# A change to a kernel

A Trainium2 kernel in Tile for eight cores. Each change is traced through the code before it is run; then its result is given, and at the end why.

## The inputs

From the reference program:

~~~python
kernel_name = 'mk_conv_attn_hybrid_d2_conv_nchw256_r2_97eb2b'
~~~

The reference program's inputs, by name, type and shape, before any split over the cores:

~~~text
x: bfloat16 [16, 128, 32, 32]
L0_conv_gamma: bfloat16 [128]
L0_conv_beta: bfloat16 [128]
L0_conv_run_mean: bfloat16 [128]
L0_conv_run_var: bfloat16 [128]
L0_conv_qkv_w: bfloat16 [384, 128]
L0_conv_qkv_b: bfloat16 [384]
L0_conv_out_w: bfloat16 [128, 128]
L0_conv_out_b: bfloat16 [128]
L1_attn_kln_weight: bfloat16 [8, 1, 16]
L1_attn_kln_bias: bfloat16 [8, 1, 16]
L1_attn_vln_weight: bfloat16 [8, 1, 16]
L1_attn_vln_bias: bfloat16 [8, 1, 16]
L1_ffn_gate_w: bfloat16 [128, 8]
L1_ffn_gate_b: bfloat16 [8]
L1_ffn_W1: bfloat16 [8, 128, 256]
L1_ffn_b1: bfloat16 [8, 256]
L1_ffn_W2: bfloat16 [8, 256, 128]
L1_ffn_b2: bfloat16 [8, 128]
~~~

## The kernel

This version passes the check below. Lines that stand in the diff are not repeated here, as marked.

~~~python
import concourse.tile as tile
from concourse import mybir, bass
from concourse.masks import make_identity
F32 = mybir.dt.float32
BF = mybir.dt.bfloat16
I32 = mybir.dt.int32
AF = mybir.ActivationFunctionType
# ... lines 8 to 13 stand in the diff
def kernel(tc, ins, outs):
    nc = tc.nc
    x = ins["x"]
    out = outs[0]
    from contextlib import ExitStack
    with ExitStack() as ctx:
# ... lines 20 to 82 stand in the diff
            a = wk.tile(shape, F32, name=nm + "a")
            nc.vector.tensor_scalar(out=sh[:], in0=v.bitcast(I32), scalar1=1, scalar2=None, op0=ALU.logical_shift_right)
            nc.vector.tensor_scalar(out=h[:], in0=v, scalar1=-0.5, scalar2=None, op0=ALU.mult)
            nc.vector.tensor_scalar(out=y.bitcast(I32), in0=sh[:], scalar1=-1.0, scalar2=1597463007.0, op0=ALU.mult, op1=ALU.add)
            for _ in range(2):
                nc.vector.tensor_tensor(out=a[:], in0=y, in1=y, op=ALU.mult)
# ... lines 89 to 146 stand in the diff
            nc.gpsimd.memset(bm[:], 1.0)
            nc.gpsimd.affine_select(out=bm[:], in_=bm[:], compare_op=ALU.is_ge, fill=0.0, base=0,
# ... lines 149 to 182 stand in the diff
            nc.vector.scalar_tensor_tensor(out=t2[:], in0=BVb[:], scalar=1.0 / 1024.0, in1=bmf, op0=ALU.mult, op1=ALU.mult)
            nc.vector.tensor_scalar(out=kWV[:], in0=t1[:], scalar1=kwc, scalar2=None, op0=ALU.mult)
# ... lines 185 to 203 stand in the diff
        C0 = cst.tile([128, 128], F32, name="C0")
        AV = {}
        def attn(b):
            steps = [(qh, kt, p) for qh in range(2) for kt in range(8) for p in range(2)]
            St = {}
            def smm(i):
                qh, kt, p = steps[i]
# ... lines 211 to 218 stand in the diff
            acc = None
            for i, (qh, kt, p) in enumerate(steps):
                if kt == 0 and p == 0:
                    acc = [pA.tile([128, 4, 2, 33], F32, name=f"acc{q}", tag=f"acc{q}") for q in range(2)]
                PT = ptp.tile([128, 2, 512], BF, name="PT")
# ... lines 224 to 229 stand in the diff
                                         start=(kt == 0 and j == 0 and qt == 0), stop=(kt == 7), skip_group_check=True)
                if kt == 7:
                    if p == 0:
                        av = wk.tile([128, 4, 4, 32], BF, name="av")
                        AV[b, qh] = av
                    rc = wk.tile([128, 4, 2, 1], F32, name="rc")
# ... lines 236 to 286 stand in the diff
            nc.gpsimd.tensor_copy(out=RR[b][:, g * 4:(g + 1) * 4], in_=rs[:, 32:36])
            yield
            sd = wk.tile([128, 36], F32, name="sd")
            nc.vector.tensor_tensor(out=sd[:], in0=rs[:], in1=vv[:], op=ALU.mult)
            nc.vector.scalar_tensor_tensor(out=sd[:, 0:32].rearrange("p (k h) -> p k h", k=4),
                                           in0=sd[:, 32:36].unsqueeze(2).to_broadcast([128, 4, 8]), scalar=1e-5,
# ... lines 293 to 308 stand in the diff
            a2 = wk.tile([128, 128], F32, name="a2")
            a3 = wk.tile([128, 128], F32, name="a3")
            sdc = wk.tile([128, 1], F32, name="sdc")
            nc.vector.tensor_copy(out=sdc[:], in_=G[:, 128:129])
            nc.vector.tensor_tensor(out=a1[:], in0=G[:, 0:128], in1=kWV[:], op=ALU.mult)
            nc.vector.scalar_tensor_tensor(out=a2[:], in0=kBV[:], scalar=sdc[:, 0:1], in1=C0[:], op0=ALU.mult, op1=ALU.add)
            nc.vector.tensor_tensor(out=a3[:], in0=Sb[:], in1=bWV[:], op=ALU.mult)
            nc.vector.tensor_tensor(out=a1[:], in0=a1[:], in1=a2[:], op=ALU.add)
            Mb = wk.tile([128, 128], BF, name="Mb")
            nc.vector.tensor_tensor(out=Mb[:], in0=a1[:], in1=a3[:], op=ALU.add)
            yield
# ... lines 320 to 328 stand in the diff
            if g == 0:
                T2B[b] = big.tile([128, 8, 128], BF, name="T2B")
# ... lines 331 to 352 stand in the diff
                nc.vector.bn_aggr(out=mv[:, i, :], in_=st[:, i, :])
            nc.gpsimd.tensor_copy(out=T2B[b][:, g * 4:(g + 1) * 4, :], in_=t2[:])
            vv = wk.tile([128, 4], F32, name="vv2")
            nc.vector.tensor_scalar(out=vv[:], in0=mv[:, :, 1], scalar1=1e-5, scalar2=None, op0=ALU.add)
            r = wk.tile([128, 4], F32, name="r2")
            yield
            rsqrt(r[:], vv[:], [128, 4], "p2")
            u2 = wk.tile([128, 4, 128], BF, name="u2")
            for i in range(4):
                nc.vector.tensor_scalar(out=u2[:, i, :], in0=t2[:, i, :], scalar1=mv[:, i, 0:1], scalar2=r[:, i:i + 1], op0=ALU.subtract, op1=ALU.mult)
            yield
            up = mtile(BF, 512)
            for i in range(4):
                nc.tensor.transpose(up[:, i * 128:(i + 1) * 128], u2[:, i, :], idb[:])
            nc.vector.tensor_copy(out=U2T[b][:, g * 512:(g + 1) * 512], in_=up[:])
            yield
            lp = mtile(F32, 32)
# ... lines 370 to 405 stand in the diff
            nc.vector.reciprocal(out=ex[:], in_=ex[:])
            nc.vector.scalar_tensor_tensor(out=ex[:], in0=th[:], scalar=1.0, in1=ex[:], op0=ALU.add, op1=ALU.mult)
# ... lines 408 to 414 stand in the diff
            cp = mtile(BF, 512)
            for i in range(4):
                nc.tensor.transpose(cp[0:8, i * 128:(i + 1) * 128], cw[:, i, :], idb[:])
# ... lines 418 to 467 stand in the diff
        def drive(main, bg, per):
            n = 0.0
            for _ in main:
                n += per
                while n >= 1:
                    n -= 1
                    next(bg, None)
# ... lines 475 to 483 stand in the diff
        drain(bg)
        drive(a0, p1(0, 0), 0.5)
        a1 = attn(1)
        bg = chain(p1(0, 1), kv(0), p2(0, 0), p2(0, 1))
# ... lines 488 to 498 stand in the diff
~~~

## The check

Each version is built for the chip and then run in the instruction-level simulator with its race detector on. The run must end, and the outputs must be finite and agree with the reference within bounds. A version can fail by a data race, a semaphore race, a deadlock, NaN or inf, wrong values, a read of memory that it has not written, or a refusal by the build. The simulator fills memory that was never written with NaN and refuses most reads of bytes that still belong to an earlier tile. Tile gives a tile its slot at its first write; tiles of one tag take their slots in the order in which the code first writes them, while other ready work may be reordered; a deadlock over slots is found when the kernel is built.

## Change 1, to the kernel above

~~~diff
--- before.py
+++ after.py
@@ -8,6 +8,7 @@
 ALU = mybir.AluOpType
 AX = mybir.AxisListType
 NB = 2
+MANUAL = {mybir.EngineType.PE, mybir.EngineType.Activation, mybir.EngineType.DVE, mybir.EngineType.SP}
 SCALE = 1.0 / (128.0 ** 0.5)
 def input_shard_spec():
     return {"x": (("core_a", "core_b", "hbm"), None, None, None)}
@@ -20,63 +21,69 @@
         cst = ctx.enter_context(tc.tile_pool(name="cst", bufs=1))
         big = ctx.enter_context(tc.tile_pool(name="big", bufs=2))
         wk = ctx.enter_context(tc.tile_pool(name="wk", bufs=2))
-        ptp = ctx.enter_context(tc.tile_pool(name="ptp", bufs=8))
+        ptp = ctx.enter_context(tc.tile_pool(name="ptp", bufs=5))
         pS = ctx.enter_context(tc.tile_pool(name="pS", bufs=2, space=bass.MemoryType.PSUM))
         pA = ctx.enter_context(tc.tile_pool(name="pA", bufs=1, space=bass.MemoryType.PSUM))
+        snd = ctx.enter_context(tc.tile_pool(name="snd", bufs=1))
         dram = ctx.enter_context(tc.tile_pool(name="dram", bufs=2, space=bass.MemoryType.DRAM))
         pM = ctx.enter_context(tc.tile_pool(name="pM", bufs=2, space=bass.MemoryType.PSUM))
+        if MANUAL:
+            ctx.enter_context(tc.manual_schedule(engines=MANUAL))
         def mtile(dt, n):
             return pM.tile([128, n], dt, name="m", tag="m")
-        idf = cst.tile([128, 128], F32, name="idf")
-        make_identity(nc, idf[:])
-        idb = cst.tile([128, 128], BF, name="idb")
-        nc.vector.tensor_copy(out=idb[:], in_=idf[:])
-        ones = cst.tile([128, 128], BF, name="ones")
-        nc.vector.memset(ones[:], 1.0)
-        VR = cst.tile([32, 128], BF, name="VR")
-        nc.vector.memset(VR[:], 0.0)
-        epsc = cst.tile([128, 1], F32, name="epsc")
-        nc.vector.memset(epsc[:], 1e-5)
+        bnp = cst.tile([128, 2], BF, name="bnp")
         Wn = cst.tile([128, 3, 128], BF, name="Wn")
         X = cst.tile([128, NB, 1024], BF, name="X")
-        bnp = cst.tile([128, 4], BF, name="bnp")
+        V1 = cst.tile([5, 128], BF, name="V1")
+        V2 = cst.tile([19, 128], BF, name="V2")
         xv = x[:, :, :, :].rearrange("b c h w -> c b (h w)")
         def colap(name):
             return ins[name][:].rearrange("(c o) -> c o", o=1)
+        def row(tl, r, name):
+            nc.sync.dma_start(out=tl[r:r + 1, :], in_=ins[name][:].rearrange("(o c) -> o c", o=1))
         with nc.allow_non_contiguous_dma(reason="per-channel parameters"):
-            nc.sync.dma_start(out=bnp[:, 3:4], in_=colap("L0_conv_run_var"))
-            nc.scalar.dma_start(out=Wn[:], in_=ins["L0_conv_qkv_w"][:, :].rearrange("(j p) c -> p j c", p=128))
-            nc.sync.dma_start(out=bnp[:, 0:1], in_=colap("L0_conv_gamma"))
-            nc.scalar.dma_start(out=X[:, 0, 0:512], in_=xv[:, 0, 0:512])
-            nc.sync.dma_start(out=X[:, 0, 512:1024], in_=xv[:, 0, 512:1024])
-            nc.sync.dma_start(out=bnp[:, 1:2], in_=colap("L0_conv_beta"))
-            nc.scalar.dma_start(out=bnp[:, 2:3], in_=colap("L0_conv_run_mean"))
-        def row(name, r):
-            nc.sync.dma_start(out=VR[r:r + 1, :], in_=ins[name][:].rearrange("(o c) -> o c", o=1))
+            nc.sync.dma_start(out=bnp[:, 0:1], in_=colap("L0_conv_run_var"))
+            nc.scalar.dma_start(out=bnp[:, 1:2], in_=colap("L0_conv_gamma"))
+        nc.sync.dma_start(out=Wn[:], in_=ins["L0_conv_qkv_w"][:, :].rearrange("(j p) c -> p j c", p=128))
+        nc.scalar.dma_start(out=X[:, 0, 0:512], in_=xv[:, 0, 0:512])
+        row(V1, 0, "L0_conv_run_mean")
+        row(V1, 1, "L0_conv_beta")
         nc.sync.dma_start(
-            out=VR[9:12, :].rearrange("t (h d) -> t h d", h=4),
+            out=V1[2:5, :].rearrange("t (h d) -> t h d", h=4),
             in_=ins["L0_conv_qkv_b"][:].rearrange("(h t d) -> t h d", h=4, t=3))
-        row("L0_conv_out_b", 4)
-        for nm, r in (("L1_attn_kln_weight", 5), ("L1_attn_kln_bias", 6)):
-            nc.sync.dma_start(out=VR[r:r + 1, :], in_=ins[nm][:, :, :].rearrange("h o d -> o (h d)"))
-        nc.sync.dma_start(out=VR[12:28, :], in_=ins["L1_ffn_b1"][:, :].rearrange("e (c p) -> (e c) p", p=128))
+        nc.sync.dma_start(out=X[:, 0, 512:1024], in_=xv[:, 0, 512:1024])
+        idb = cst.tile([128, 128], BF, name="idb")
+        make_identity(nc, idb[:])
+        ones = cst.tile([128, 128], BF, name="ones")
+        epsc = cst.tile([128, 1], F32, name="epsc")
+        nc.vector.memset(epsc[:], 1e-5)
+        nc.vector.memset(ones[:], 1.0)
+        QZ = {}
+        for b in range(NB):
+            QZ[b] = big.tile([128, 4, 1024], BF, name="QZ")
+            nc.gpsimd.memset(QZ[b][:], 0.0)
+        row(V2, 0, "L0_conv_out_b")
+        for nm, r in (("L1_attn_kln_weight", 1), ("L1_attn_kln_bias", 2)):
+            nc.sync.dma_start(out=V2[r:r + 1, :], in_=ins[nm][:, :, :].rearrange("h o d -> o (h d)"))
+        nc.sync.dma_start(out=V2[3:19, :], in_=ins["L1_ffn_b1"][:, :].rearrange("e (c p) -> (e c) p", p=128))
         nc.sync.dma_start(out=X[:, 1, :], in_=xv[:, 1, :])
         OWn = cst.tile([128, 128], BF, name="OWn")
-        nc.sync.dma_start(out=OWn[:], in_=ins["L0_conv_out_w"][:, :])
         WVb = cst.tile([128, 128], BF, name="WVb")
-        nc.sync.dma_start(out=WVb[:], in_=ins["L1_attn_vln_weight"][:, :, :].rearrange("h o d -> o (h d)").to_broadcast([128, 128]))
         BVb = cst.tile([128, 128], BF, name="BVb")
-        nc.sync.dma_start(out=BVb[:], in_=ins["L1_attn_vln_bias"][:, :, :].rearrange("h o d -> o (h d)").to_broadcast([128, 128]))
         GW = cst.tile([128, 8], BF, name="GW")
-        nc.sync.dma_start(out=GW[:], in_=ins["L1_ffn_gate_w"][:, :])
         GBb = cst.tile([128, 8], BF, name="GBb")
-        nc.sync.dma_start(out=GBb[:], in_=ins["L1_ffn_gate_b"][:].rearrange("(o c) -> o c", o=1).to_broadcast([128, 8]))
         B2 = cst.tile([8, 128], BF, name="B2")
-        nc.sync.dma_start(out=B2[:], in_=ins["L1_ffn_b2"][:, :])
         W1 = cst.tile([128, 8, 256], BF, name="W1")
-        nc.sync.dma_start(out=W1[:], in_=ins["L1_ffn_W1"][:, :, :].rearrange("e d h -> d e h"))
         W2 = cst.tile([128, 8, 2, 128], BF, name="W2")
-        nc.sync.dma_start(out=W2[:], in_=ins["L1_ffn_W2"][:, :, :].rearrange("e (c p) d -> p e c d", p=128))
+        def late_loads():
+            nc.sync.dma_start(out=OWn[:], in_=ins["L0_conv_out_w"][:, :])
+            nc.sync.dma_start(out=WVb[:], in_=ins["L1_attn_vln_weight"][:, :, :].rearrange("h o d -> o (h d)").to_broadcast([128, 128]))
+            nc.sync.dma_start(out=BVb[:], in_=ins["L1_attn_vln_bias"][:, :, :].rearrange("h o d -> o (h d)").to_broadcast([128, 128]))
+            nc.sync.dma_start(out=GW[:], in_=ins["L1_ffn_gate_w"][:, :])
+            nc.sync.dma_start(out=GBb[:], in_=ins["L1_ffn_gate_b"][:].rearrange("(o c) -> o c", o=1).to_broadcast([128, 8]))
+            nc.sync.dma_start(out=B2[:], in_=ins["L1_ffn_b2"][:, :])
+            nc.sync.dma_start(out=W1[:], in_=ins["L1_ffn_W1"][:, :, :].rearrange("e d h -> d e h"))
+            nc.sync.dma_start(out=W2[:], in_=ins["L1_ffn_W2"][:, :, :].rearrange("e (c p) d -> p e c d", p=128))
         def rsqrt(y, v, shape, nm):
             sh = wk.tile(shape, I32, name=nm + "s")
             h = wk.tile(shape, F32, name=nm + "h")
@@ -89,58 +96,99 @@
                 nc.vector.tensor_tensor(out=a[:], in0=a[:], in1=h[:], op=ALU.mult)
                 nc.vector.scalar_tensor_tensor(out=y, in0=a[:], scalar=1.5, in1=y, op0=ALU.add, op1=ALU.mult)
         sdv = cst.tile([128, 1], F32, name="sdv")
-        nc.scalar.activation(sdv[:], bnp[:, 3:4], AF.Sqrt, bias=epsc[:, 0:1])
+        warm = cst.tile([128, 1], F32, name="warm")
+        nc.scalar.activation(warm[:], epsc[:], AF.Sqrt)
+        nc.scalar.activation(sdv[:], bnp[:, 0:1], AF.Sqrt, bias=epsc[:, 0:1])
+        nc.scalar.activation(warm[:], epsc[:], AF.Exp)
         nc.vector.reciprocal(out=sdv[:], in_=sdv[:])
         sg = cst.tile([128, 1], F32, name="sg")
-        nc.vector.tensor_tensor(out=sg[:], in0=sdv[:], in1=bnp[:, 0:1], op=ALU.mult)
-        tb0 = cst.tile([128, 1], F32, name="tb0")
-        nc.vector.tensor_tensor(out=tb0[:], in0=sg[:], in1=bnp[:, 2:3], op=ALU.mult)
-        tb = cst.tile([128, 1], BF, name="tb")
-        nc.vector.tensor_tensor(out=tb[:], in0=bnp[:, 1:2], in1=tb0[:], op=ALU.subtract)
+        nc.vector.tensor_tensor(out=sg[:], in0=sdv[:], in1=bnp[:, 1:2], op=ALU.mult)
         wps = mtile(BF, 384)
         for j in range(3):
             nc.tensor.transpose(wps[:, j * 128:(j + 1) * 128], Wn[:, j, :], idb[:])
         wview = wps[:].rearrange("c (h t d) -> c t h d", h=4, t=3)
         WTs = cst.tile([128, 3, 128], BF, name="WTs")
         WTu = cst.tile([128, 3, 128], BF, name="WTu")
-        for t in (0, 2):
-            nc.vector.tensor_copy(out=WTu[:, t, :].rearrange("c (h d) -> c h d", h=4), in_=wview[:, t])
-        for t in (1, 0, 2):
+        for t in (1, 0):
             nc.vector.tensor_scalar(out=WTs[:, t, :].rearrange("c (h d) -> c h d", h=4), in0=wview[:, t], scalar1=sg[:, 0:1], scalar2=None, op0=ALU.mult)
-        vps = mtile(BF, 32)
-        nc.tensor.transpose(vps[:], VR[:], idb[0:32, 0:32])
-        cols = cst.tile([128, 32], F32, name="cols")
-        nc.vector.tensor_copy(out=cols[:], in_=vps[:])
-        bps = mtile(F32, 4)
-        for t in (0, 2):
-            nc.tensor.matmul(bps[:, t:t + 1], WTu[:, t, :], tb[:], start=True, stop=True)
+        nc.vector.tensor_copy(out=WTu[:, 0, :].rearrange("c (h d) -> c h d", h=4), in_=wview[:, 0])
         bq = cst.tile([128, 3], F32, name="bq")
-        for t in (0, 2):
-            nc.vector.tensor_tensor(out=bq[:, t:t + 1], in0=bps[:, t:t + 1], in1=cols[:, 9 + t:10 + t], op=ALU.add)
+        cols = cst.tile([128, 5], F32, name="cols")
+        cols2 = cst.tile([128, 19], F32, name="cols2")
         QT, KT, VA = {}, {}, {}
-        def qkv(b):
+        def kmm(b, ck):
+            p = mtile(F32, 512)
+            nc.tensor.matmul(p[:], WTs[:, 1, :], X[:, b, ck * 512:(ck + 1) * 512], start=True, stop=True)
+            return p
+        def qkv_tiles(b):
             QT[b] = big.tile([128, 1024], BF, name="QT")
             KT[b] = big.tile([128, 1024], BF, name="KT")
             VA[b] = big.tile([128, 8, 4, 33], BF, name="VA")
             nc.gpsimd.memset(VA[b][:, :, :, 32:33], 1.0)
-            def kq(t, ck):
-                p = mtile(F32, 512)
-                nc.tensor.matmul(p[:], WTs[:, t, :], X[:, b, ck * 512:(ck + 1) * 512], start=True, stop=True)
-                if t == 1:
-                    nc.vector.tensor_copy(out=KT[b][:, ck * 512:(ck + 1) * 512], in_=p[:])
-                elif b == 0:
-                    nc.scalar.activation(QT[b][:, ck * 512:(ck + 1) * 512], p[:], AF.Identity, bias=bq[:, 0:1])
-                else:
-                    nc.vector.tensor_scalar(out=QT[b][:, ck * 512:(ck + 1) * 512], in0=p[:], scalar1=bq[:, 0:1], scalar2=None, op0=ALU.add)
-            def vv(g):
-                p = mtile(F32, 512)
-                for i in range(4):
-                    kt = g * 4 + i
-                    nc.tensor.matmul(p[:, i * 128:(i + 1) * 128], X[:, b, kt * 128:(kt + 1) * 128], WTs[:, 2, :], start=True, stop=True)
-                nc.vector.tensor_copy(out=VA[b][:, g * 4:(g + 1) * 4, :, 0:32],
-                                      in_=p[:].rearrange("p (k h d) -> p k h d", k=4, h=4))
-            for f, a in ((kq, (1, 0)), (kq, (0, 0)), (vv, (0,)), (kq, (1, 1)), (vv, (1,)), (kq, (0, 1))):
-                f(*a)
+        def kev(b, ck, p):
+            nc.vector.tensor_copy(out=KT[b][:, ck * 512:(ck + 1) * 512], in_=p[:])
+        def qmm(b, ck):
+            p = mtile(F32, 512)
+            nc.tensor.matmul(p[:], WTs[:, 0, :], X[:, b, ck * 512:(ck + 1) * 512], start=True, stop=True)
+            return p
+        def qev(b, ck, p, act):
+            c = slice(ck * 512, (ck + 1) * 512)
+            if act:
+                nc.scalar.activation(QT[b][:, c], p[:], AF.Identity, bias=bq[:, 0:1])
+            else:
+                nc.vector.tensor_scalar(out=QT[b][:, c], in0=p[:], scalar1=bq[:, 0:1], scalar2=None, op0=ALU.add)
+            for h in range(4):
+                nc.sync.dma_start(out=QZ[b][32 * h:32 * h + 32, h, c], in_=QT[b][32 * h:32 * h + 32, c])
+        def vv_(b, g):
+            p = mtile(F32, 512)
+            for i in range(4):
+                kt = g * 4 + i
+                nc.tensor.matmul(p[:, i * 128:(i + 1) * 128], X[:, b, kt * 128:(kt + 1) * 128], WTs[:, 2, :], start=True, stop=True)
+            nc.vector.tensor_copy(out=VA[b][:, g * 4:(g + 1) * 4, :, 0:32],
+                                  in_=p[:].rearrange("p (k h d) -> p k h d", k=4, h=4))
+        qkv_tiles(0)
+        kp = kmm(0, 0)
+        nc.scalar.activation(KT[0][:, 0:128], kp[:, 0:128], AF.Identity)
+        vps = pA.tile([128, 8], BF, name="vps", tag="acc0")
+        nc.tensor.transpose(vps[:, 0:5], V1[:], idb[0:5, 0:5])
+        nc.vector.tensor_copy(out=cols[:], in_=vps[:, 0:5])
+        tb0 = cst.tile([128, 1], F32, name="tb0")
+        nc.vector.tensor_tensor(out=tb0[:], in0=sg[:], in1=cols[:, 0:1], op=ALU.mult)
+        tb = cst.tile([128, 1], BF, name="tb")
+        nc.vector.tensor_tensor(out=tb[:], in0=cols[:, 1:2], in1=tb0[:], op=ALU.subtract)
+        bps = pA.tile([128, 4], F32, name="bps", tag="acc1")
+        nc.tensor.matmul(bps[:, 0:1], WTu[:, 0, :], tb[:], start=True, stop=True)
+        nc.vector.tensor_tensor(out=bq[:, 0:1], in0=bps[:, 0:1], in1=cols[:, 2:3], op=ALU.add)
+        nc.scalar.activation(KT[0][:, 128:512], kp[:, 128:512], AF.Identity)
+        for t, dst in ((2, WTs), (2, WTu)):
+            if dst is WTs:
+                nc.vector.tensor_scalar(out=dst[:, t, :].rearrange("c (h d) -> c h d", h=4), in0=wview[:, t], scalar1=sg[:, 0:1], scalar2=None, op0=ALU.mult)
+            else:
+                nc.vector.tensor_copy(out=dst[:, t, :].rearrange("c (h d) -> c h d", h=4), in_=wview[:, t])
+        qp = qmm(0, 0)
+        qev(0, 0, qp, True)
+        late_loads()
+        def qkv_rest0():
+            vv_(0, 0)
+            yield
+            kp = kmm(0, 1)
+            kev(0, 1, kp)
+            yield
+            vv_(0, 1)
+            yield
+            qp = qmm(0, 1)
+            qev(0, 1, qp, False)
+            yield
+        def qkv1():
+            qkv_tiles(1)
+            for ck in range(2):
+                kp = kmm(1, ck)
+                yield
+                kev(1, ck, kp)
+                qp = qmm(1, ck)
+                yield
+                qev(1, ck, qp, False)
+                vv_(1, ck)
                 yield
         K = {}
         def consts():
@@ -149,34 +197,32 @@
                                     pattern=[[-16, 8], [0, 16]], channel_multiplier=1)
             nc.gpsimd.affine_select(out=bm[:], in_=bm[:], compare_op=ALU.is_ge, fill=0.0, base=15,
                                     pattern=[[16, 8], [0, 16]], channel_multiplier=-1)
-            nc.gpsimd.iota(rev[:], pattern=[[-1, 8]], base=8, channel_multiplier=0, allow_small_or_imprecise_dtypes=True)
-            nc.gpsimd.memset(zero[:], 0.0)
-            nc.vector.tensor_scalar(out=Cm[:], in0=idf[:], scalar1=-1.0 / 128.0, scalar2=None, op0=ALU.add)
-            nc.vector.scalar_tensor_tensor(out=Cg[:], in0=bmf, scalar=-1.0 / 16.0, in1=idf[:], op0=ALU.mult, op1=ALU.add)
-            nc.vector.tensor_copy(out=RX[:, 0:128], in_=idf[:])
-            nc.vector.tensor_copy(out=RX[:, 128:256], in_=Cg[:])
-            yield
-            p = mtile(BF, 128)
-            nc.tensor.transpose(p[:], OWn[:], idb[:])
-            nc.vector.tensor_copy(out=RW[:, 0:128], in_=p[:])
-            p = mtile(F32, 256)
-            nc.tensor.matmul(p[:, 0:128], OWn[:], Cg[:], start=True, stop=True)
-            nc.tensor.matmul(p[:, 128:256], Cm[:], OWn[:], start=True, stop=True)
-            nc.vector.tensor_copy(out=RW[:, 128:256], in_=p[:, 0:128])
-            nc.vector.tensor_copy(out=COW[:], in_=p[:, 128:256])
-            yield
+            yield
+            nc.vector.tensor_scalar(out=Cm[:], in0=idb[:], scalar1=-1.0 / 128.0, scalar2=None, op0=ALU.add)
+            nc.vector.scalar_tensor_tensor(out=RXd[:, 0:128], in0=bmf, scalar=-1.0 / 16.0, in1=idb[:], op0=ALU.mult, op1=ALU.add)
+            nc.vector.tensor_scalar(out=RXd[:, 128:136], in0=bm[:, :, 0], scalar1=0.25, scalar2=-1.0 / 32.0, op0=ALU.mult, op1=ALU.add)
+            p = mtile(BF, 256)
+            nc.tensor.transpose(p[:, 0:128], OWn[:], idb[:])
+            nc.tensor.transpose(p[:, 128:147], V2[:], idb[0:19, 0:19])
+            nc.vector.tensor_copy(out=RWt[:], in_=p[:, 0:128])
+            nc.vector.tensor_copy(out=cols2[:], in_=p[:, 128:147])
+            yield
+            p = mtile(F32, 272)
+            nc.tensor.matmul(p[:, 0:136], OWn[:], RXd[:], start=True, stop=True)
+            nc.tensor.matmul(p[:, 136:264], Cm[:], OWn[:], start=True, stop=True)
+            nc.tensor.matmul(p[:, 264:265], WTu[:, 2, :], tb[:], start=True, stop=True)
+            nc.vector.tensor_copy(out=RWd[:], in_=p[:, 0:136])
+            nc.vector.tensor_copy(out=COW[:], in_=p[:, 136:264])
             bvc = cst.tile([128, 1], BF, name="bvc")
-            nc.vector.tensor_copy(out=bvc[:], in_=bq[:, 2:3])
+            nc.vector.tensor_tensor(out=bvc[:], in0=p[:, 264:265], in1=cols[:, 4:5], op=ALU.add)
+            yield
             p = mtile(F32, 4)
-            nc.tensor.matmul(p[:, 0:1], RW[:, 0:128], bvc[:], start=True, stop=True)
+            nc.tensor.matmul(p[:, 0:1], RWt[:], bvc[:], start=True, stop=True)
             obc = cst.tile([128, 1], F32, name="obc")
-            nc.vector.tensor_tensor(out=obc[:], in0=p[:, 0:1], in1=cols[:, 4:5], op=ALU.add)
+            nc.vector.tensor_tensor(out=obc[:], in0=p[:, 0:1], in1=cols2[:, 0:1], op=ALU.add)
             nc.vector.tensor_scalar(out=OBC[:], in0=ones[:], scalar1=obc[:, 0:1], scalar2=None, op0=ALU.mult)
-            p = mtile(F32, 256)
-            nc.tensor.matmul(p[:], OBC[:], RX[:], start=True, stop=True)
-            nc.vector.tensor_copy(out=OB[:], in_=p[:])
-            yield
-            kwc, kbc = cols[:, 5:6], cols[:, 6:7]
+            yield
+            kwc, kbc = cols2[:, 1:2], cols2[:, 2:3]
             t1 = cst.tile([128, 128], F32, name="cst1")
             t2 = cst.tile([128, 128], F32, name="cst2")
             nc.vector.scalar_tensor_tensor(out=t1[:], in0=WVb[:], scalar=1.0 / 1024.0, in1=bmf, op0=ALU.mult, op1=ALU.mult)
@@ -185,19 +231,16 @@
             nc.vector.tensor_scalar(out=bWV[:], in0=t1[:], scalar1=kbc, scalar2=None, op0=ALU.mult)
             nc.vector.tensor_scalar(out=kBV[:], in0=t2[:], scalar1=kwc, scalar2=None, op0=ALU.mult)
             nc.vector.tensor_scalar(out=t2[:], in0=t2[:], scalar1=kbc, scalar2=1024.0, op0=ALU.mult, op1=ALU.mult)
-            nc.vector.tensor_tensor(out=C0[:], in0=t2[:], in1=idf[:], op=ALU.add)
+            nc.vector.tensor_tensor(out=C0[:], in0=t2[:], in1=idb[:], op=ALU.add)
             yield
         bm = cst.tile([128, 8, 16], F32, name="bm")
         bmf = bm[:].rearrange("p h d -> p (h d)")
-        rev = cst.tile([128, 8], F32, name="rev")
-        zero = cst.tile([128, 8], F32, name="zero")
         Cm = cst.tile([128, 128], BF, name="Cm")
-        Cg = cst.tile([128, 128], BF, name="Cg")
-        RX = cst.tile([128, 256], BF, name="RX")
-        RW = cst.tile([128, 256], BF, name="RW")
+        RXd = cst.tile([128, 136], BF, name="RXd")
+        RWd = cst.tile([128, 136], BF, name="RWd")
+        RWt = cst.tile([128, 128], BF, name="RWt")
         COW = cst.tile([128, 128], BF, name="COW")
         OBC = cst.tile([128, 128], BF, name="OBC")
-        OB = cst.tile([128, 256], F32, name="OB")
         kWV = cst.tile([128, 128], F32, name="kWV")
         bWV = cst.tile([128, 128], F32, name="bWV")
         kBV = cst.tile([128, 128], F32, name="kBV")
@@ -211,8 +254,12 @@
                 S = pS.tile([128, 2, 512], F32, name="S", tag="S")
                 for j in range(2):
                     h = 2 * p + j
-                    nc.tensor.matmul(S[:, j, :], KT[b][32 * h:32 * h + 32, kt * 128:(kt + 1) * 128],
-                                     QT[b][32 * h:32 * h + 32, qh * 512:(qh + 1) * 512], start=True, stop=True)
+                    if b == 0 and i < 8:
+                        nc.tensor.matmul(S[:, j, :], KT[b][32 * h:32 * h + 32, kt * 128:(kt + 1) * 128],
+                                         QT[b][32 * h:32 * h + 32, qh * 512:(qh + 1) * 512], start=True, stop=True)
+                    else:
+                        nc.tensor.matmul(S[:, j, :], KT[b][:, kt * 128:(kt + 1) * 128],
+                                         QZ[b][:, h, qh * 512:(qh + 1) * 512], start=True, stop=True)
                 St[i] = S
             smm(0)
             smm(1)
@@ -224,6 +271,7 @@
                 nc.scalar.activation(PT[:], St.pop(i)[:], AF.Exp, scale=SCALE)
                 if i + 2 < len(steps):
                     smm(i + 2)
+                yield
                 for j in range(2):
                     for qt in range(4):
                         nc.tensor.matmul(acc[p][:, qt, j, :], PT[:, j, qt * 128:(qt + 1) * 128], VA[b][:, kt, 2 * p + j, :],
@@ -236,51 +284,49 @@
                     nc.vector.reciprocal(out=rc[:], in_=acc[p][:, :, :, 32:33])
                     nc.vector.tensor_tensor(out=av[:, :, 2 * p:2 * p + 2, :], in0=acc[p][:, :, :, 0:32],
                                             in1=rc[:].to_broadcast([128, 4, 2, 32]), op=ALU.mult)
-                yield
-        AVT, TF, NN, RR = {}, {}, {}, {}
+        AVT, NN, RR, XT, AT = {}, {}, {}, {}, {}
         T2B, U2T, CWT, CWB = {}, {}, {}, {}
         def p1(b, g):
             if g == 0:
                 AVT[b] = big.tile([128, 1024], BF, name="AVT")
-                TF[b] = big.tile([128, 8, 128], F32, name="TF")
                 NN[b] = big.tile([128, 8, 132], BF, name="NN")
                 RR[b] = big.tile([128, 8], F32, name="RR")
+                XT[b] = big.tile([128, 256], BF, name="XT")
+                AT[b] = big.tile([128, 256], BF, name="AT")
                 nc.gpsimd.memset(NN[b][:, :, 128:129], 1.0)
+                nc.gpsimd.tensor_copy(out=XT[b][:, 0:128], in_=idb[:])
+                nc.gpsimd.tensor_copy(out=AT[b][:, 0:128], in_=RWt[:])
             av = AV[b, g]
-            t = TF[b]
             tp = mtile(BF, 512)
             for qt in range(4):
                 nc.tensor.transpose(tp[:, qt * 128:(qt + 1) * 128], av[:, qt].rearrange("p h d -> p (h d)"), idb[:])
             nc.vector.tensor_copy(out=AVT[b][:, g * 512:(g + 1) * 512], in_=tp[:])
             yield
-            d = wk.tile([128, 4, 128], BF, name="d")
-            st = wk.tile([128, 4, 6], F32, name="st")
-            mv = wk.tile([128, 4, 2], F32, name="mv")
+            d = wk.tile([128, 4, 136], BF, name="d")
             for i2 in range(2):
-                p = mtile(F32, 512)
+                p = mtile(F32, 272)
                 for i in range(2):
                     tt = g * 4 + i2 * 2 + i
-                    o = p[:, i * 256:(i + 1) * 256]
-                    nc.tensor.matmul(o, AVT[b][:, tt * 128:(tt + 1) * 128], RW[:], start=True, stop=False)
-                    nc.tensor.matmul(o, X[:, b, tt * 128:(tt + 1) * 128], RX[:], start=False, stop=True)
-                pv = p[:].rearrange("p (k s c) -> p k s c", k=2, s=2)
-                nc.vector.tensor_tensor(out=d[:, i2 * 2:i2 * 2 + 2, :], in0=pv[:, :, 1, :],
-                                        in1=OB[:, 128:256].unsqueeze(1).to_broadcast([128, 2, 128]), op=ALU.add)
-                nc.vector.tensor_tensor(out=t[:, g * 4 + i2 * 2:g * 4 + i2 * 2 + 2, :], in0=pv[:, :, 0, :],
-                                        in1=OB[:, 0:128].unsqueeze(1).to_broadcast([128, 2, 128]), op=ALU.add)
-            yield
-            sq = wk.tile([128, 4, 128], BF, name="sq")
+                    o = p[:, i * 136:(i + 1) * 136]
+                    nc.tensor.matmul(o, X[:, b, tt * 128:(tt + 1) * 128], RXd[:], start=True, stop=False)
+                    nc.tensor.matmul(o, OBC[:], RXd[:], start=False, stop=False)
+                    nc.tensor.matmul(o, AVT[b][:, tt * 128:(tt + 1) * 128], RWd[:], start=False, stop=True)
+                nc.vector.tensor_copy(out=d[:, i2 * 2:i2 * 2 + 2, :].rearrange("p k c -> p (k c)"), in_=p[:])
+                yield
+            sq = wk.tile([128, 4, 136], BF, name="sq")
             nc.vector.tensor_tensor(out=sq[:], in0=d[:], in1=d[:], op=ALU.mult)
             vv = wk.tile([128, 36], F32, name="vv")
-            ss = wk.tile([128, 32], F32, name="ss")
-            nc.vector.tensor_reduce(out=ss[:], in_=sq[:].rearrange("p k (h d) -> p (k h) d", d=16), axis=AX.X, op=ALU.add)
-            yield
-            for i in range(4):
-                nc.vector.bn_stats(out=st[:, i, :], in_=t[:, g * 4 + i, :])
-            nc.vector.tensor_scalar(out=vv[:, 0:32], in0=ss[:], scalar1=1.0 / 15.0, scalar2=None, op0=ALU.mult)
-            for i in range(4):
-                nc.vector.bn_aggr(out=mv[:, i, :], in_=st[:, i, :])
-            nc.vector.tensor_scalar(out=vv[:, 32:36], in0=mv[:, :, 1], scalar1=1e-5, scalar2=None, op0=ALU.add)
+            ss = wk.tile([128, 4, 8], F32, name="ss")
+            s9 = wk.tile([128, 4], F32, name="s9")
+            s1 = wk.tile([128, 4], F32, name="s1")
+            nc.vector.tensor_reduce(out=s9[:], in_=sq[:, :, 128:136], axis=AX.X, op=ALU.add)
+            for k in range(2):
+                nc.vector.tensor_reduce(out=ss[:, 2 * k:2 * k + 2, :], in_=sq[:, 2 * k:2 * k + 2, 0:128].rearrange("p k (h d) -> p k h d", d=16), axis=AX.X, op=ALU.add)
+            yield
+            nc.vector.tensor_reduce(out=s1[:], in_=ss[:], axis=AX.X, op=ALU.add)
+            nc.vector.tensor_scalar(out=vv[:, 0:32], in0=ss[:].rearrange("p k h -> p (k h)"), scalar1=1.0 / 15.0, scalar2=None, op0=ALU.mult)
+            nc.vector.tensor_tensor(out=s1[:], in0=s1[:], in1=s9[:], op=ALU.add)
+            nc.vector.tensor_scalar(out=vv[:, 32:36], in0=s1[:], scalar1=1.0 / 128.0, scalar2=1e-5, op0=ALU.mult, op1=ALU.add)
             yield
             rs = wk.tile([128, 36], F32, name="rs")
             rsqrt(rs[:], vv[:], [128, 36], "p1")
@@ -293,16 +339,17 @@
                                            in1=sd[:, 0:32].rearrange("p (k h) -> p k h", k=4), op0=ALU.mult, op1=ALU.add)
             nc.vector.reciprocal(out=sd[:, 0:32], in_=sd[:, 0:32])
             nc.vector.tensor_tensor(out=NN[b][:, g * 4:(g + 1) * 4, 0:128].rearrange("p k (h d) -> p k h d", d=16),
-                                    in0=d[:].rearrange("p k (h d) -> p k h d", d=16),
+                                    in0=d[:, :, 0:128].rearrange("p k (h d) -> p k h d", d=16),
                                     in1=sd[:, 0:32].rearrange("p (k h) -> p k h", k=4).unsqueeze(3).to_broadcast([128, 4, 8, 16]), op=ALU.mult)
             yield
-        MM = {}
         def kv(b):
             n = NN[b]
             G = mtile(F32, 132)
             Sb = mtile(F32, 128)
             for tt in range(8):
                 nc.tensor.matmul(G[:, 0:129], n[:, tt, 0:128], n[:, tt, 0:129], start=(tt == 0), stop=(tt == 7))
+                if tt == 3:
+                    yield
             for tt in range(8):
                 nc.tensor.matmul(Sb[:], ones[:], n[:, tt, 0:128], start=(tt == 0), stop=(tt == 7))
             a1 = wk.tile([128, 128], F32, name="a1")
@@ -320,9 +367,8 @@
             mp = mtile(F32, 256)
             nc.tensor.matmul(mp[:, 0:128], Cm[:], Mb[:], start=True, stop=True)
             nc.tensor.matmul(mp[:, 128:256], COW[:], Mb[:], start=True, stop=True)
-            Mc = wk.tile([128, 256], BF, name="Mc")
-            nc.vector.tensor_copy(out=Mc[:], in_=mp[:])
-            MM[b] = Mc
+            nc.vector.tensor_copy(out=XT[b][:, 128:256], in_=mp[:, 0:128])
+            nc.vector.tensor_copy(out=AT[b][:, 128:256], in_=mp[:, 128:256])
             yield
         bc = [128, 4, 8]
         def p2(b, g):
@@ -331,22 +377,24 @@
                 U2T[b] = big.tile([128, 1024], BF, name="U2T")
                 CWT[b] = big.tile([8, 1024], BF, name="CWT")
                 CWB[b] = big.tile([128, 8, 1024], BF, name="CWB")
-            t = TF[b]
-            Mc = MM[b]
-            p = mtile(F32, 512)
-            for i in range(4):
-                tt = g * 4 + i
-                o = p[:, i * 128:(i + 1) * 128]
-                nc.tensor.matmul(o, X[:, b, tt * 128:(tt + 1) * 128], Mc[:, 0:128], start=True, stop=False)
-                nc.tensor.matmul(o, OBC[:], Mc[:, 0:128], start=False, stop=False)
-                nc.tensor.matmul(o, AVT[b][:, tt * 128:(tt + 1) * 128], Mc[:, 128:256], start=False, stop=True)
             t2 = wk.tile([128, 4, 128], F32, name="t2")
             st = wk.tile([128, 4, 6], F32, name="st2")
             mv = wk.tile([128, 4, 2], F32, name="mv2")
-            for i in range(4):
-                tt = g * 4 + i
-                nc.vector.scalar_tensor_tensor(out=t2[:, i, :], in0=p[:, i * 128:(i + 1) * 128], scalar=RR[b][:, tt:tt + 1], in1=t[:, tt, :], op0=ALU.mult, op1=ALU.add)
-            yield
+            for i2 in range(2):
+                p = mtile(F32, 512)
+                for i in range(2):
+                    tt = g * 4 + i2 * 2 + i
+                    o = p[:, i * 256:(i + 1) * 256]
+                    nc.tensor.matmul(o, X[:, b, tt * 128:(tt + 1) * 128], XT[b][:], start=True, stop=False)
+                    nc.tensor.matmul(o, OBC[:], XT[b][:], start=False, stop=False)
+                    nc.tensor.matmul(o, AVT[b][:, tt * 128:(tt + 1) * 128], AT[b][:], start=False, stop=True)
+                for i in range(2):
+                    tt = g * 4 + i2 * 2 + i
+                    k = i2 * 2 + i
+                    nc.vector.tensor_copy(out=t2[:, k, :], in_=p[:, i * 256:i * 256 + 128])
+                    nc.vector.scalar_tensor_tensor(out=t2[:, k, :], in0=p[:, i * 256 + 128:i * 256 + 256], scalar=RR[b][:, tt:tt + 1],
+                                                   in1=t2[:, k, :], op0=ALU.mult, op1=ALU.add)
+                yield
             for i in range(4):
                 nc.vector.bn_stats(out=st[:, i, :], in_=t2[:, i, :])
             for i in range(4):
@@ -370,36 +418,25 @@
             for i in range(4):
                 tt = g * 4 + i
                 nc.tensor.matmul(lp[:, i * 8:(i + 1) * 8], U2T[b][:, tt * 128:(tt + 1) * 128], GW[:], start=True, stop=True)
-            lg = wk.tile(bc, F32, name="lg")
-            nc.vector.tensor_tensor(out=lg[:], in0=lp[:].rearrange("p (k e) -> p k e", e=8), in1=GBb[:].unsqueeze(1).to_broadcast(bc), op=ALU.add)
             def T(nm, sh=bc):
                 return wk.tile(sh, F32, name=nm)
-            def rmax(src, nm):
-                m = T(nm, [128, 4])
-                nc.vector.tensor_reduce(out=m[:], in_=src, axis=AX.X, op=ALU.max)
-                return m[:].unsqueeze(2).to_broadcast(bc)
             def TT(o, a, b_, op):
                 nc.vector.tensor_tensor(out=o, in0=a, in1=b_, op=op)
-            revb = rev[:].unsqueeze(1).to_broadcast(bc)
-            m1 = rmax(lg[:], "m1")
+            lg = T("lg")
+            TT(lg[:], lp[:].rearrange("p (k e) -> p k e", e=8), GBb[:].unsqueeze(1).to_broadcast(bc), ALU.add)
+            v8 = T("v8")
+            for i in range(4):
+                nc.vector.max(out=v8[:, i, :], in_=lg[:, i, :])
             z = T("z")
-            TT(z[:], lg[:], m1, ALU.subtract)
+            TT(z[:], lg[:], v8[:, :, 0:1].to_broadcast(bc), ALU.subtract)
             th = T("th")
             nc.scalar.activation(th[:], z[:], AF.Tanh, scale=0.5)
-            yield
-            def onehot(src, mx, nm):
-                k = T(nm)
-                TT(k[:], src, mx, ALU.is_equal)
-                TT(k[:], k[:], revb, ALU.mult)
-                mm = rmax(k[:], nm + "m")
-                TT(k[:], k[:], mm, ALU.is_equal)
-                return k
-            o1 = onehot(z[:], zero[:, 0:4].unsqueeze(2).to_broadcast(bc), "o1")
-            z2 = T("z2")
-            nc.vector.scalar_tensor_tensor(out=z2[:], in0=o1[:], scalar=-1e30, in1=z[:], op0=ALU.mult, op1=ALU.add)
-            m2 = rmax(z2[:], "m2")
-            o2 = onehot(z2[:], m2, "o2")
-            TT(o1[:], o1[:], o2[:], ALU.add)
+            nc.vector.memset(v8[:, :, 2:8], 3e38)
+            yield
+            lr = T("lr")
+            for i in range(4):
+                nc.vector.match_replace(out=lr[:, i, :], in_to_replace=v8[:, i, :], in_values=lg[:, i, :], imm_value=3e38)
+            TT(lr[:], lr[:], lg[:], ALU.not_equal)
             yield
             ex = T("ex")
             nc.vector.tensor_scalar(out=ex[:], in0=th[:], scalar1=-1.0, scalar2=1.0, op0=ALU.mult, op1=ALU.add)
@@ -408,7 +445,7 @@
             sm = T("smx", [128, 4])
             nc.vector.tensor_reduce(out=sm[:], in_=ex[:], axis=AX.X, op=ALU.add)
             nc.vector.reciprocal(out=sm[:], in_=sm[:])
-            TT(ex[:], ex[:], o1[:], ALU.mult)
+            TT(ex[:], ex[:], lr[:], ALU.mult)
             cw = wk.tile(bc, BF, name="cw")
             TT(cw[:], ex[:], sm[:].unsqueeze(2).to_broadcast(bc), ALU.mult)
             yield
@@ -418,50 +455,86 @@
             nc.vector.tensor_copy(out=CWT[b][:, g * 512:(g + 1) * 512], in_=cp[0:8, :])
             cd = dram.tile([8, 512], BF, name="cd")
             nc.sync.dma_start(out=cd[:], in_=CWT[b][:, g * 512:(g + 1) * 512])
-            for h in range(2):
-                nc.sync.dma_start(out=CWB[b][:, 4 * h:4 * h + 4, g * 512:(g + 1) * 512],
-                                  in_=cd[4 * h:4 * h + 4, :].unsqueeze(0).to_broadcast([128, 4, 512]))
-            yield
-        MINE = {}
-        EVERY = {}
-        def ffn(b):
-            MINE[b] = big.tile([128, 1024], BF, name="MINE")
-            y = [pA.tile([128, 512], F32, name=f"y{ck}", tag=f"acc{ck}") for ck in range(2)]
-            for ck in range(2):
-                nc.tensor.matmul(y[ck][:], B2[:], CWT[b][:, ck * 512:(ck + 1) * 512], start=True, stop=False, skip_group_check=True)
+            for h in range(4):
+                nc.sync.dma_start(out=CWB[b][:, 2 * h:2 * h + 2, g * 512:(g + 1) * 512],
+                                  in_=cd[2 * h:2 * h + 2, :].unsqueeze(0).to_broadcast([128, 2, 512]))
+            yield
+        UNITS = [(0, (0, 1)), (1, (0,)), (1, (1,))]
+        ov = out[:, :, :, :].rearrange("(r b) c h w -> b c r (h w)", b=2)
+        steps = [(u, k) for u in range(3) for k in range(16 if u == 0 else 8)]
+        ZT, HM, Y = {}, {}, {}
+        LAG = 2
+        def w1(i):
+            u, k = steps[i]
+            b, gs = UNITS[u]
+            zt = pS.tile([128, 2, 512], F32, name="zt", tag="S")
+            for j in range(2):
+                e, hc, g = (k // 2, k % 2, gs[j]) if len(gs) == 2 else (k, j, gs[0])
+                nc.tensor.matmul(zt[:, j, :], W1[:, e, hc * 128:(hc + 1) * 128], U2T[b][:, g * 512:(g + 1) * 512], start=True, stop=True)
+            ZT[i] = zt
+        def yinit(u):
+            b, gs = UNITS[u]
+            Y[u] = {}
+            for g in gs:
+                y = pA.tile([128, 512], F32, name=f"y{g}", tag=f"acc{g}")
+                nc.tensor.matmul(y[:], B2[:], CWT[b][:, g * 512:(g + 1) * 512], start=True, stop=False, skip_group_check=True)
                 for i in range(4):
-                    nc.tensor.matmul(y[ck][:, i * 128:(i + 1) * 128], T2B[b][:, ck * 4 + i, :], idb[:], start=False, stop=False, skip_group_check=True)
-            ZT = {}
-            def w1(k):
-                e, hc = k // 2, k % 2
-                zt = pS.tile([128, 1024], F32, name="zt", tag="S")
-                for ck in range(2):
-                    nc.tensor.matmul(zt[:, ck * 512:(ck + 1) * 512], W1[:, e, hc * 128:(hc + 1) * 128], U2T[b][:, ck * 512:(ck + 1) * 512], start=True, stop=True)
-                ZT[k] = zt
+                    nc.tensor.matmul(y[:, i * 128:(i + 1) * 128], T2B[b][:, g * 4 + i, :], idb[:], start=False, stop=False, skip_group_check=True)
+                Y[u][g] = y
+        def gelu(i):
+            u, k = steps[i]
+            b, gs = UNITS[u]
+            zt = ZT.pop(i)
+            ht = ptp.tile([128, 2, 512], BF, name="ht")
+            hm = ptp.tile([128, 2, 512], BF, name="hm")
+            if len(gs) == 2:
+                nc.scalar.activation(ht[:], zt[:], AF.Gelu, bias=cols2[:, 3 + k:4 + k])
+                cwb = CWB[b][:, k // 2, :].rearrange("p (j t) -> p j t", j=2)
+            else:
+                for j in range(2):
+                    nc.scalar.activation(ht[:, j, :], zt[:, j, :], AF.Gelu, bias=cols2[:, 3 + 2 * k + j:4 + 2 * k + j])
+                cwb = CWB[b][:, k, gs[0] * 512:(gs[0] + 1) * 512].unsqueeze(1).to_broadcast([128, 2, 512])
+            HM[i] = hm
+            eng = nc.gpsimd if (u == 0 and k % 3 == 1) else nc.vector
+            eng.tensor_tensor(out=hm[:], in0=ht[:], in1=cwb, op=ALU.mult)
+        def w2(i):
+            u, k = steps[i]
+            b, gs = UNITS[u]
+            if k == 0:
+                yinit(u)
+            hm = HM.pop(i)
+            n = 16 if u == 0 else 8
+            for j in range(2):
+                e, hc, g = (k // 2, k % 2, gs[j]) if len(gs) == 2 else (k, j, gs[0])
+                last = k == n - 1 and (len(gs) == 2 or j == 1)
+                nc.tensor.matmul(Y[u][g][:], W2[:, e, hc, :], hm[:, j, :], start=False, stop=last, skip_group_check=True)
+            if k == n - 1:
+                finish(u)
+        def finish(u):
+            b, gs = UNITS[u]
+            T = 512 * len(gs)
+            mine = snd.tile([128, T], BF, name=f"mine{u}")
+            every = snd.tile([128, 8, T], BF, name=f"every{u}")
+            for n, g in enumerate(gs):
+                nc.vector.tensor_copy(out=mine[:, n * 512:(n + 1) * 512], in_=Y[u][g][:])
+            with tc.collective(replica_groups=[list(range(8))], shared_outs=[every[:]], sems=1) as cc:
+                (recv,) = cc.sems
+                cc.remote_dma_broadcast_einops(every[:], mine[:], remote_sem=recv, repeat="R p f -> S p R f")
+                cc.wait_inc(recv, 16, acquire=[every[:]])
+            for r in range(8):
+                nc.sync.dma_start(out=ov[b][:, r, gs[0] * 512:gs[0] * 512 + T], in_=every[:, r, :])
+        def ffn():
             w1(0)
             w1(1)
-            for k in range(16):
-                e, hc = k // 2, k % 2
-                ht = ptp.tile([128, 1024], BF, name="ht")
-                nc.scalar.activation(ht[:], ZT.pop(k)[:], AF.Gelu, bias=cols[:, 12 + k:13 + k])
-                if k + 2 < 16:
-                    w1(k + 2)
-                hm = ptp.tile([128, 1024], BF, name="hm")
-                nc.vector.tensor_tensor(out=hm[:], in0=ht[:], in1=CWB[b][:, e, :], op=ALU.mult)
-                for ck in range(2):
-                    nc.tensor.matmul(y[ck][:], W2[:, e, hc, :], hm[:, ck * 512:(ck + 1) * 512], start=False, stop=(k == 15), skip_group_check=True)
-                yield
-            for ck in range(2):
-                nc.vector.tensor_copy(out=MINE[b][:, ck * 512:(ck + 1) * 512], in_=y[ck][:])
-            EVERY[b] = big.tile([128, 8, 1024], BF, name="EVERY")
-            with tc.collective(replica_groups=[list(range(8))], shared_outs=[EVERY[b][:]], sems=1) as cc:
-                (recv,) = cc.sems
-                cc.remote_dma_broadcast_einops(EVERY[b][:], MINE[b][:], remote_sem=recv, repeat="R p f -> S p R f")
-                cc.wait_inc(recv, 16, acquire=[EVERY[b][:]])
-            ov = out[:, :, :, :].rearrange("(r b) c h w -> b c r (h w)", b=2)
-            for r in range(8):
-                nc.sync.dma_start(out=ov[b][:, r, :], in_=EVERY[b][:, r, :])
-            yield
+            for i in range(len(steps)):
+                yield
+                gelu(i)
+                if i + 2 < len(steps):
+                    w1(i + 2)
+                if i >= LAG:
+                    w2(i - LAG)
+            for i in range(len(steps) - LAG, len(steps)):
+                w2(i)
         def chain(*gens):
             for g in gens:
                 yield from g
@@ -475,9 +548,8 @@
         def drain(bg):
             for _ in bg:
                 pass
-        drain(qkv(0))
         a0 = attn(0)
-        bg = chain(consts(), qkv(1))
+        bg = chain(qkv_rest0(), consts(), qkv1())
         for i in range(16):
             next(a0)
             next(bg, None)
@@ -488,11 +560,9 @@
         for i in range(16):
             next(a1)
             next(bg, None)
-            next(bg, None)
         bg = chain(bg, p1(1, 0))
-        drive(a1, bg, 1.0)
+        drive(a1, bg, 1.2)
         drain(bg)
         bg = chain(p1(1, 1), kv(1), p2(1, 0), p2(1, 1))
-        drive(ffn(0), bg, 2.0)
+        drive(ffn(), bg, 1.3)
         drain(bg)
-        drain(ffn(1))
~~~

### Trace

1. Hunks in order.
- Header: `MANUAL` = PE, Activation, DVE, SP.
- Setup: `ptp` 8→5 bufs, pool `snd`, `tc.manual_schedule`; `idf` and `VR` go, `V1`/`V2` come; `QZ` (tag in `big`, 2 tiles); `late_loads`.
- QKV: split into `kmm/kev/qmm/qev/vv_`; `vps` and `bps` on tags acc0/acc1.
- `consts`: `RXd`, `RWd`, `RWt`, `cols2`.
- `attn`: full-row scores through `QZ`, yield moved before PV.
- `p1`, `kv`, `p2`: `d` 136 wide, `XT`/`AT`, no `TF`/`MM`.
- Gate: `max` and `match_replace`.
- FFN: three units, three collectives.
- Driver: new rates.

2. PSUM. `pS` is two slots of `[128, 2, 512]` F32 (4 KiB), 4 banks; acc0 and acc1 take 2; `m` takes 2. Eight of eight. `kwc` and `kbc` now read `cols2`, and no printed line still uses `idf`.

3. SBUF. `big` gains `QZ` (2 × 8 KiB) plus `XT`/`AT` (2 KiB), and loses `TF` (8), `MINE` (4) and `EVERY` (32). `snd` adds 2+16+1+8+1+8 = 36 KiB. Three `ptp` tags of 2 KiB drop from 48 to 30 KiB. The net is a decrease of about 8 KiB, with small changes in `cst` and `wk`. Space is no suspect.

4. Does the in-order start deadlock on tag `m`? `wps` and `kp` take the two slots, and `qp` needs one of them again. The last reads of `wps` are the `(2, WTs), (2, WTu)` copies on DVE, written before `qp = qmm(0, 0)`. `kp` is last read by `KT[0][:, 128:512]`, also written before `qp = qmm(0, 0)`. Each wait points at earlier code, so PE, DVE and Activation in code order form no cycle.

5. Parameter rows. `V1` rows 0, 1 and 2:5 are all written; `V2` rows 0, 1, 2 and 3:19 are all written. The transposes put out 5 and 19 bf16 columns, odd counts. The Trainium skill's PSUM page says an odd count of 2-byte elements zeroes the half-word after the last. That is `vps` column 5 of 8 and `p` column 147 of 256; nothing reads either. Starts at byte 0 and 256 are word-aligned. `cols` = mean, beta, then q, k, v biases; `bq` uses 2:3 and `bvc` uses 4:5. The bias of `bq[:, 0:1]` is the only column read.

6. `attn(0)` against `qkv_rest0`. First `next(a0)`: smm(0), smm(1), exp(0), smm(2), yield. Then `vv_(0, 0)` writes `VA[0]` blocks 0..3, and the second `next` runs PV(0). KT columns 512+ are written in trip 2; smm(8) (kt=4) is issued at i=6. `VA` blocks 4..7 come in trip 3; PV(8) runs later. QT/QZ columns 512+ come in trip 4; smm(16) is at i=14. Each is written first.

7. `QZ` values. Head h has rows 32h..32h+31 copied from QT, the rest from `nc.gpsimd.memset(QZ[b][:], 0.0)`. A 128-row contraction with `KT[b]` then gives head h only. DMA writes follow the memset in code, so Tile orders them. For b=0, i<8 the 32-row form stays; its two row tiles write `S[:, 0, :]` and `S[:, 1, :]`, 2 KiB each, different banks.

8. The moved yield. After 16 trips, the tail of i=15 (PV and second half of `av`) has not been written. Does `p1(0, 0)` read `AV[0, 0]` too early? `drive(..., 0.5)` first calls `p1` after two trips of `a0`; the first of them finishes i=15. The same resume runs that tail before i=16 allocates new `acc`. At the end the `for` exhausts `a0`, so i=31 is complete. For b=1, 16 calls of the background cover `p1(0, 1)` (7), `kv(0)` (3) and six of `p2(0, 0)`; `p1(1, 0)` comes well later. The two `av` slots: (1,0) reuses (0,0), read by then; (1,1) reuses (0,1), read at the start of that background.

9. `consts` before `p1`. Yields are 4 + 5 + 6 = 15 in the chain, and `drain(bg)` follows. `RWt`, `RXd`, `RWd` and `OBC` precede their readers.

10. Algebra of `p1`. `RXd[:, 128:136]` = bm/4 − 1/32 = 4(bm/16 − 1/128), so the squares sum to 16Σ(group mean − mean)². Added to the within-group squares, divided by 128, that is the variance `bn_aggr` gave. The column groups of 136 in one bank run one after the other: each `start=True` comes after the previous group's `stop=True`, so cleared bits hurt no open group. In `p2`, `XT` = [I | Cm·Mb] and `AT` = [RWt | COWᵀ·Mb] yield the residual and the attention term; 2 × 256 F32 fill one bank. Each DVE instruction there has one PSUM input.

11. The gate. `max` gives eight sorted logits; columns 2:8 become 3e38 after `z` reads column 0. `match_replace` then marks the top two with 3e38, and `not_equal` against `lg` makes the 0/1 mask. Could the 3e38 entries match? Only spots already replaced, and writing 3e38 there changes nothing. A tie takes the first two positions, as the `rev` scheme did. 3e38 is finite and leaves in the comparison.

12. FFN indices. Unit 0: k = 2e+hc, bias `3 + k`; units 1 and 2: e=k, hc=j, bias `3 + 2k + j`. Both match `"(e c) p"`. `zt[:, j, :]` is one bank each.

13. Is U2T/CWB of b=1 written before use? Background: `p1(1, 1)` nexts 1–7, `kv(1)` 8–10, `p2(1, 0)` 11–19, `p2(1, 1)` 20–28. U2T is the fifth segment: 15 and 24. CWB is the ninth: 19 and 28. w1(16) runs after 15 trips × 1.3 → 19; gelu(16) after 17 → 22; w1(24) after 23 → 29; gelu(24) after 25 → 32. All covered.

14. Slots in FFN. yinit(1) at w2(16) follows `finish(0)` in w2(15); unit 1 takes acc0 and unit 2 acc1. `hm` holds at most about three of five at LAG 2. The Pool products use SBUF only and appear only in u=0.

15. Collectives. Each unit has its own `mine{u}` and `every{u}`, bufs=1, never rewritten, so no send buffer is overwritten. Sizes T = 1024, 512, 512 match `gs[0] * 512 + T`; together they cover both batches. SP's output DMAs for unit 0 come at i=17, after 23 nexts, so the later `cd`/`CWB` DMAs wait behind them on SP. That wait ends when peers send, and peers need nothing from this core's later code. Which queue `cc.wait_inc` uses under the manual order is not printed.

16. Weighing. Writes precede reads at each boundary, the slot waits go backward in code, and the values agree. The riskiest new access is unit 1's read of `CWB[1]` at gelu(16), closed by `drive(ffn(), bg, 1.3)` with 22 nexts against 19. What remains is the manual order around three collectives. The forecast is a pass.

Verdict before the run: it passes the check (chance of passing: 77 in 100).

### Result

The version passed the check.

## Why change 1 passed

A near version read memory that it had not written, or went out of bounds:

~~~text
concourse.bass_interp.WorkerFailure: Worker process crashed during simulation: 1 (exit code 1), 2 (exit code 1), 3 (exit code 1), 4 (exit code 1), 5 (exit code 1), 6 (exit code 1), 7 (exit code 1), 8 (exit code 1)
Worker 1 raised RuntimeError: Attempt to read data for sbuf tensor VA_183 (id: 34) accessed memory that's partially uninitialized
(The other workers' errors are in this exception's `raised`, and on stderr.)
~~~

From that version to this one:

~~~diff
--- before.py
+++ after.py
@@ -272,4 +272,5 @@
                 if i + 2 < len(steps):
                     smm(i + 2)
+                yield
                 for j in range(2):
                     for qt in range(4):
@@ -284,5 +285,4 @@
                     nc.vector.tensor_tensor(out=av[:, :, 2 * p:2 * p + 2, :], in0=acc[p][:, :, :, 0:32],
                                             in1=rc[:].to_broadcast([128, 4, 2, 32]), op=ALU.mult)
-                yield
         AVT, NN, RR, XT, AT = {}, {}, {}, {}, {}
         T2B, U2T, CWT, CWB = {}, {}, {}, {}
~~~

The easiest place to break is the first trip of `attn(0)`. The change drops `drain(qkv(0))`, which in the passing kernel filled `VA[0]` before attention began. Now only `nc.gpsimd.memset(VA[b][:, :, :, 32:33], 1.0)` precedes it; columns 0:32 come from `vv_(0, 0)`, which runs in the first `next(bg, None)`, after the first `next(a0)`.

The moved `yield` keeps this right. It stands before the PV matmuls, so the first `next(a0)` ends after `smm(2)`. `vv_(0, 0)` then writes key blocks 0 to 3, and PV(0) is written in the second `next(a0)`. Blocks 4 to 7 come in trip 3, before PV(8) in trip 10.

The near version has the `yield` after PV. Its first `next(a0)` reads `VA[b][:, kt, 2 * p + j, :]` with only column 32 of 33 written. The message says `VA_183` is "partially uninitialized", which fits; it does not name the reader, but only the PV matmuls read `VA`, and of these only PV(0) is written ahead of its `vv_` call. The deciding rule comes from the code, and the message bears it out: a read written ahead of its producer has no earlier write of those bytes to wait for.

The trace in hindsight. The forecast was right. Step 6 decided it: it places `vv_(0, 0)` before PV(0), which runs only in the second `next(a0)`, and the near run shows what happens otherwise. Step 16 picked `CWB[1]` at gelu(16) as the riskiest access; its 22 nexts against 19 recount correctly, but the near run broke at `VA`. Recounted and sound as well: the 15 yields of step 9, step 8's 7 + 3 + 6, step 13's 28, and the 8 KiB decrease of step 3. Step 15 left open where `cc.wait_inc` runs; by default it executes nothing and holds no engine itself, and later accesses of `every` wait for the count, so this doubt closes. The simulator pass settles nothing about the chip.

To carry over. When a drained setup phase becomes a background generator stepped beside its consumer, write out which lines run before each `yield` of the first trips, and check that every consumer read is written after its producer, a partial memset not counting as the producer.
